# A change to a kernel

A Trainium2 kernel in Tile for eight cores. Each change is traced through the code before it is run; then its result is given, and at the end why.

## The inputs

From the reference program:

~~~python
kernel_name = 'mk_adj_resnorm_d1_adj_r2_5202cc'
~~~

The reference program's inputs, by name, type and shape, before any split over the cores:

~~~text
x: bfloat16 [128, 128, 384]
adj: bfloat16 [128, 128, 128]
L0_gnn_wq: bfloat16 [384, 384]
L0_gnn_bq: bfloat16 [384]
L0_gnn_wk: bfloat16 [384, 384]
L0_gnn_bk: bfloat16 [384]
L0_gnn_wv: bfloat16 [384, 384]
L0_gnn_bv: bfloat16 [384]
L0_gnn_wo: bfloat16 [384, 384]
L0_gnn_bo: bfloat16 [384]
L0_gnn_w1: bfloat16 [384, 1536]
L0_gnn_b1: bfloat16 [1536]
L0_gnn_w2: bfloat16 [1536, 384]
L0_gnn_b2: bfloat16 [384]
L0_gnn_alpha1: bfloat16 [384]
L0_gnn_gamma1: bfloat16 [384]
L0_gnn_alpha2: bfloat16 [384]
L0_gnn_gamma2: bfloat16 [384]
~~~

## The kernel

This version passes the check below.

~~~python
from concourse import bass, mybir
from concourse.libnrt import (
    PhysicalAddress,
    get_dma_mask_from_physical,
    logical_to_physical_core_id,
)
from concourse.masks import make_identity
BF = mybir.dt.bfloat16
F32 = mybir.dt.float32
ACTF = mybir.ActivationFunctionType
ALU = mybir.AluOpType
AX = mybir.AxisListType
ENG = mybir.EngineType
NB = 16
G = 4
NG = NB // G
NL = 2
D = 384
H = 8
DH = 48
FF = 1536
KT = 3
FT = 12
SCALE = DH**-0.5
ROOT_D = D**0.5
def input_shard_spec():
    return {}
def _phys(logical, node):
    return logical_to_physical_core_id(logical, node, trn_type="TRN2")
def kernel(tc, ins, outs):
    nc = tc.nc
    V, S, P, T = nc.vector, nc.scalar, nc.gpsimd, nc.tensor
    out = outs[0]
    w = {k[7:]: v for k, v in ins.items() if k.startswith("L0_gnn_")}
    x_in, adj_in = ins["x"], ins["adj"]
    import contextlib
    with contextlib.ExitStack() as es:
        cst = es.enter_context(tc.sbuf_pool(name="cst", bufs=1))
        big = es.enter_context(tc.sbuf_pool(name="big", bufs=2))
        wk2 = es.enter_context(tc.sbuf_pool(name="wk2", bufs=2))
        sm = es.enter_context(tc.sbuf_pool(name="sm", bufs=8))
        ps = es.enter_context(tc.psum_pool(name="ps", bufs=8))
        def bank():
            return ps.tile([128, 512], F32, name="bank")
        def half(tile):
            return tile[:].bitcast(BF)
        rx = cst.tile([128, 7, NL, D], BF, name="rx")
        dpool = es.enter_context(tc.tile_pool(name="dpool", bufs=1, space=bass.MemoryType.DRAM))
        rxd = dpool.tile([7, NB - NL, 128, D], BF, name="rxd")
        res = cst.tile([128, NB, D], BF, name="res")
        x_all = cst.tile([128, NB, D], BF, name="x_all")
        adj_all = cst.tile([128, NB, 128], BF, name="adj_all")
        ident = cst.tile([128, 128], BF, name="ident")
        pid = nc.sync.partition_id()
        def load_x(lo, hi):
            nc.sync.dma_start(out=x_all[:, lo:hi, :],
                              in_=x_in[bass.ds(pid * NB + lo, hi - lo)].rearrange("b p d -> p b d"))
        def load_adj(lo, hi):
            nc.sync.dma_start(out=adj_all[:, lo:hi, :],
                              in_=adj_in[bass.ds(pid * NB + lo, hi - lo)].rearrange("b p d -> p b d"))
        def wload(name, kt, n, eng):
            t = cst.tile([128, kt, n], BF, name=name + "_sb")
            eng.dma_start(out=t[:], in_=w[name].rearrange("(k p) n -> p k n", p=128))
            return t
        vec = cst.tile([28, 128], BF, name="vec")
        V.memset(vec[:], 0.0)
        V.memset(vec[0:1, :].rearrange("o (g c) -> o g c", c=32)[:, :, :16], 1.0)
        warm = cst.tile([128, 512], BF, name="warm")
        V.memset(warm[:], 0.0)
        wqd = wload("wq", KT, D, nc.scalar)
        for i, nme in enumerate(("bq", "bk")):
            lo = 22 + 3 * i
            nc.scalar.dma_start(out=vec[lo : lo + 2, :].rearrange("t (g c) -> t g c", c=32),
                                in_=w[nme].rearrange("(t g e) -> t g e", t=2, e=DH)[:, :, :32])
            nc.scalar.dma_start(out=vec[lo + 2 : lo + 3, :].rearrange("o (g j c) -> o g j c", j=2, c=16),
                                in_=w[nme].rearrange("(o j g e) -> o g j e", o=1, j=2, e=DH)[:, :, :, 32:])
        make_identity(nc, ident[:])
        load_x(0, 2)
        load_x(2, 4)
        wkd = wload("wk", KT, D, nc.sync)
        load_adj(0, 4)
        wv = wload("wv", KT, D, nc.sync)
        for i, nme in enumerate(("alpha1", "gamma1", "bv")):
            P.dma_start(out=vec[13 + 3 * i : 16 + 3 * i, :], in_=w[nme].rearrange("(t c) -> t c", c=128))
        P.dma_start(out=vec[1:13, :], in_=w["b1"].rearrange("(t c) -> t c", c=128))
        wo = wload("wo", KT, D, nc.sync)
        def bcast(name):
            t = cst.tile([128, D], BF, name=name + "_b")
            nc.sync.dma_start(out=t[:], in_=w[name][:].partition_broadcast(128))
            return t
        bo_b = bcast("bo")
        load_x(4, 8)
        load_adj(4, 8)
        al1_b = bcast("alpha1")
        ga1_b = bcast("gamma1")
        b2_b = bcast("b2")
        w1 = wload("w1", KT, FF, nc.sync)
        w2 = wload("w2", FT, D, nc.sync)
        al2_b = bcast("alpha2")
        ga2_b = bcast("gamma2")
        for g in range(2, NG):
            load_x(g * G, g * G + G)
            load_adj(g * G, g * G + G)
        mhalf = cst.tile([128, 1], F32, name="mhalf")
        V.memset(mhalf[:], -0.5)
        tick = cst.tile([128, 1], F32, name="tick")
        S.activation(tick[:], mhalf[:], ACTF.Exp)
        wps = bank()
        for _ in range(9):
            T.matmul(wps[:], warm[:, :128], warm[:], start=True, stop=True)
        wqp = cst.tile([128, KT, 3, 128], BF, name="wqp")
        wkp = cst.tile([128, KT, 3, 128], BF, name="wkp")
        def permute(wp, wd):
            src = wd[:].rearrange("p k (h e) -> p k h e", e=DH)
            V.tensor_copy(wp[:, :, 0:2, :].rearrange("p k t (g c) -> p k (t g) c", c=32), src[:, :, :, :32])
            dst = wp[:, :, 2, :].rearrange("p k (g j c) -> p k g j c", j=2, c=16)
            for j in range(2):
                V.tensor_copy(dst[:, :, :, j, :], src[:, :, 4 * j : 4 * j + 4, 32:])
        vtb = cst.tile([128, 28], BF, name="vtb")
        vt = cst.tile([128, 28], F32, name="vt")
        modd = cst.tile([128, 1], F32, name="modd")
        bqs = cst.tile([128, 3], F32, name="bqs")
        def consts_vt():
            tp = bank()
            T.transpose(half(tp)[:, :28], vec[:], ident[:28, :28])
            V.tensor_copy(vtb[:], half(tp)[:, :28])
            V.tensor_copy(vt[:], half(tp)[:, :28])
        def consts_qk():
            tp = bank()
            T.transpose(half(tp)[:, :28], vec[:], ident[:28, :28])
            V.tensor_copy(vt[:, 22:28], half(tp)[:, 22:28])
            V.tensor_copy(vt[:, 0:1], half(tp)[:, 0:1])
            V.tensor_scalar(out=bqs[:], in0=vt[:, 22:25], scalar1=SCALE, scalar2=None, op0=ALU.mult)
            V.tensor_scalar(out=modd[:], in0=vt[:, 0:1], scalar1=-1.0, scalar2=1.0, op0=ALU.mult, op1=ALU.add)
        bo_c = cst.tile([128, D], F32, name="bo_c")
        b1c = cst.tile([128, FT], F32, name="b1c")
        gb_b = cst.tile([128, D], BF, name="gb_b")
        al2_f = cst.tile([128, D], F32, name="al2_f")
        def consts_late():
            tp = bank()
            T.transpose(half(tp)[:, :28], vec[:], ident[:28, :28])
            V.tensor_copy(vtb[:, 1:22], half(tp)[:, 1:22])
            V.tensor_copy(vt[:, 1:22], half(tp)[:, 1:22])
            p = bank()
            for k in range(KT):
                T.matmul(p[:, :D], vtb[:, 19 + k : 20 + k].to_broadcast([128, 128]), wo[:, k, :],
                         start=k == 0, stop=k == KT - 1)
            V.tensor_add(bo_c[:], p[:, :D], bo_b[:])
            V.tensor_add(gb_b[:], ga1_b[:], b2_b[:])
        def consts_ffn():
            p2 = bank()
            for f in range(FT):
                for k in range(KT):
                    T.matmul(p2[:, f : f + 1], w1[:, k, f * 128 : (f + 1) * 128], vtb[:, 16 + k : 17 + k],
                             start=k == 0, stop=k == KT - 1)
            V.tensor_add(b1c[:], vt[:, 1:13], p2[:, :FT])
            for k in range(KT):
                V.tensor_scalar(out=w1[:, k, :], in0=w1[:, k, :], scalar1=vt[:, 13 + k : 14 + k], scalar2=None,
                                op0=ALU.mult)
            V.tensor_scalar(out=al2_f[:], in0=al2_b[:], scalar1=ROOT_D, scalar2=None, op0=ALU.mult)
        def inv_root(dst, src, eps):
            P.tensor_scalar(out=dst[:], in0=src, scalar1=eps, scalar2=None, op0=ALU.add)
            P.tensor_tensor(out=dst[:], in0=dst[:], in1=mhalf[:], op=ALU.pow)
        st = {}
        rl_all = cst.tile([128, NB, H], F32, name="rl_all")
        et_all = cst.tile([128, NB, 128], BF, name="et_all")
        vs = []
        for i in range(8):
            v = cst.tile([128, H, DH + 1], BF, name=f"v{i}")
            P.memset(v[:, :, DH : DH + 1], 1.0)
            vs.append(v)
        def stage_ax(g, k):
            d = st.setdefault(g, {})
            if k == 0:
                d["xT"] = big.tile([128, KT, 512], BF, name="xT")
                d["qT"] = big.tile([128, 3, 512], BF, name="qT")
                d["kT"] = big.tile([128, 4, 512], BF, name="kT")
                d["x1T"] = big.tile([128, KT, 512], BF, name="x1T")
            tp = bank()
            for b in range(G):
                T.transpose(half(tp)[:, b * 128 : (b + 1) * 128], x_all[:, g * G + b, k * 128 : (k + 1) * 128],
                            ident[:])
            V.tensor_copy(d["xT"][:, k, :], half(tp)[:, :512])
        def stage_aj(g):
            tp = bank()
            for b in range(G):
                T.transpose(half(tp)[:, b * 128 : (b + 1) * 128], adj_all[:, g * G + b, :], ident[:])
            S.activation(et_all[:, g * G : (g + 1) * G, :].rearrange("p b k -> p (b k)"), half(tp)[:, :512], ACTF.Exp)
        def stage_aq(g, t):
            d = st[g]
            p = bank()
            for k in range(KT):
                T.matmul(p[:], wqp[:, k, t, :], d["xT"][:, k, :], start=k == 0, stop=k == KT - 1)
            S.activation(d["qT"][:, t, :], p[:], ACTF.Identity, bias=bqs[:, t : t + 1], scale=SCALE)
        def stage_ak(g, t):
            d = st[g]
            p = bank()
            for k in range(KT):
                T.matmul(p[:], wkp[:, k, t, :], d["xT"][:, k, :], start=k == 0, stop=k == KT - 1)
            bias = vt[:, 25 + t : 26 + t]
            if t < 2:
                V.tensor_scalar(out=d["kT"][:, t, :], in0=p[:], scalar1=bias, scalar2=None, op0=ALU.add)
            else:
                V.tensor_scalar(out=d["kT"][:, 2, :], in0=p[:], scalar1=bias, scalar2=vt[:, 0:1], op0=ALU.add,
                                op1=ALU.mult)
                V.tensor_scalar(out=d["kT"][:, 3, :], in0=p[:], scalar1=bias, scalar2=modd[:], op0=ALU.add,
                                op1=ALU.mult)
        def stage_av(g, b):
            p = bank()
            for k in range(KT):
                T.matmul(p[:, :D], st[g]["xT"][:, k, b * 128 : (b + 1) * 128], wv[:, k, :], start=k == 0,
                         stop=k == KT - 1)
            S.activation(vs[(g * G + b) % 8][:, :, :DH], p[:, :D].rearrange("p (h c) -> p h c", c=DH), ACTF.Copy)
        bt = {}
        def stage_b1(i0):
            d = st[i0 // G]
            sp = [bank() for _ in range(4)]
            for b in range(2):
                cs = slice((i0 + b) % G * 128, ((i0 + b) % G + 1) * 128)
                for j in range(2):
                    for g in range(4):
                        r = slice(32 * g, 32 * g + 32)
                        o = sp[g][:, (b * 2 + j) * 128 : (b * 2 + j + 1) * 128]
                        T.matmul(o, d["kT"][r, j, cs], d["qT"][r, j, cs], start=True, stop=False,
                                 tile_position=(32 * g, 0))
                    for g in range(4):
                        r = slice(32 * g, 32 * g + 32)
                        o = sp[g][:, (b * 2 + j) * 128 : (b * 2 + j + 1) * 128]
                        T.matmul(o, d["kT"][r, 2 + j, cs], d["qT"][r, 2, cs], start=False, stop=True,
                                 tile_position=(32 * g, 0))
            pe = wk2.tile([128, 4, 2, 2, 128], BF, name="pe")
            for g in range(4):
                S.activation(pe[:, g].rearrange("p b j q -> p (b j q)"), sp[g][:], ACTF.Exp)
            for b in range(2):
                pr = wk2.tile([128, 4, 2, 128], BF, name="pr", bufs=4)
                bt[i0 + b] = {"pr": pr}
                V.tensor_tensor(out=pr[:], in0=pe[:, :, b],
                                in1=et_all[:, i0 + b, :].unsqueeze(1).unsqueeze(1).to_broadcast([128, 4, 2, 128]),
                                op=ALU.mult)
        def stage_b2a(i):
            e = bt[i]
            e["xb"] = xb = wk2.tile([128, D], F32, name="xb", bufs=4)
            P.tensor_tensor(out=xb[:], in0=x_all[:, i, :], in1=bo_c[:], op=ALU.add)
            cx = bank()
            v = vs[i % 8]
            for h in range(H):
                T.matmul(cx[:, h * 49 : (h + 1) * 49], e["pr"][:, h % 4, h // 4, :], v[:, h, :],
                         start=True, stop=True)
            c3 = cx[:, : H * 49].rearrange("p (h c) -> p h c", c=49)
            rl = rl_all[:, i, :]
            V.reciprocal(rl, c3[:, :, DH])
            e["cxn"] = cxn = wk2.tile([128, H, DH], BF, name="cxn")
            V.tensor_tensor(out=cxn[:], in0=c3[:, :, :DH], in1=rl.unsqueeze(2).to_broadcast([128, H, DH]), op=ALU.mult)
        def stage_b2b(i):
            e = bt[i]
            ct = bank()
            cf = e["cxn"][:].rearrange("p h c -> p (h c)")
            for k in range(KT):
                T.transpose(half(ct)[:, k * 128 : (k + 1) * 128], cf[:, k * 128 : (k + 1) * 128], ident[:])
            e["cT"] = cT = wk2.tile([128, D], BF, name="cT")
            V.tensor_copy(cT[:], half(ct)[:, :D])
        def stage_b3(i):
            e = bt[i]
            ao = bank()
            for k in range(KT):
                T.matmul(ao[:, :D], e["cT"][:, k * 128 : (k + 1) * 128], wo[:, k, :], start=k == 0, stop=k == KT - 1)
            r = wk2.tile([128, D], F32, name="r")
            V.tensor_tensor(out=r[:], in0=ao[:, :D], in1=e["xb"][:], op=ALU.add)
            sq = wk2.tile([128, D], BF, name="sq")
            ss = sm.tile([128, 1], F32, name="ss")
            S.activation(sq[:], r[:], ACTF.Square, accum_out=ss[:])
            rs = sm.tile([128, 1], F32, name="rs")
            inv_root(rs, ss[:], 1e-6 * D)
            e["rn"] = rn = wk2.tile([128, D], BF, name="rn")
            P.tensor_scalar(out=rn[:], in0=r[:], scalar1=rs[:], scalar2=ROOT_D, op0=ALU.mult, op1=ALU.mult)
        def stage_b4(i):
            e, d = bt.pop(i), st[i // G]
            cs = slice(i % G * 128, (i % G + 1) * 128)
            rt = bank()
            for k in range(KT):
                T.transpose(half(rt)[:, k * 128 : (k + 1) * 128], e["rn"][:, k * 128 : (k + 1) * 128], ident[:])
            V.tensor_copy(d["x1T"][:, :, cs], half(rt)[:, :D].rearrange("p (k q) -> p k q", k=KT))
            rr = wk2.tile([128, D], BF, name="rr", bufs=12)
            d["rr", i] = rr
            P.tensor_tensor(out=rr[:], in0=e["rn"][:], in1=al1_b[:], op=ALU.mult)
            P.tensor_tensor(out=rr[:], in0=rr[:], in1=gb_b[:], op=ALU.add)
        def stage_c(g, f):
            d = st[g]
            if f == 0:
                d["hT"] = big.tile([128, FT, 512], BF, name="hT")
            p = bank()
            for k in range(KT):
                T.matmul(p[:], w1[:, k, f * 128 : (f + 1) * 128], d["x1T"][:, k, :], start=k == 0, stop=k == KT - 1)
            S.activation(d["hT"][:, f, :], p[:], ACTF.Silu, bias=b1c[:, f : f + 1])
        def stage_d(i):
            d = st[i // G]
            cs = slice(i % G * 128, (i % G + 1) * 128)
            y = bank()
            for f in range(FT):
                T.matmul(y[:, :D], d["hT"][:, f, cs], w2[:, f, :], start=f == 0, stop=f == FT - 1)
            xg = wk2.tile([128, D], BF, name="xg")
            V.tensor_tensor(out=xg[:], in0=x_all[:, i, :], in1=ga2_b[:], op=ALU.add)
            s = wk2.tile([128, D], F32, name="s")
            V.tensor_tensor(out=s[:], in0=y[:, :D], in1=d["rr", i][:], op=ALU.add)
            sq = wk2.tile([128, D], BF, name="sq")
            ss = sm.tile([128, 1], F32, name="ss")
            S.activation(sq[:], s[:], ACTF.Square, accum_out=ss[:])
            rs = sm.tile([128, 1], F32, name="rs")
            inv_root(rs, ss[:], 1e-6 * D)
            z = wk2.tile([128, D], BF, name="z")
            V.scalar_tensor_tensor(out=z[:], in0=s[:], scalar=rs[:], in1=al2_f[:], op0=ALU.mult, op1=ALU.mult)
            u = wk2.tile([128, D], BF, name="u")
            V.tensor_tensor(out=u[:], in0=z[:], in1=xg[:], op=ALU.add)
            bs = sm.tile([128, 6], F32, name="bs")
            V.bn_stats(out=bs[:], in_=u[:])
            mv = sm.tile([128, 2], F32, name="mv")
            V.bn_aggr(out=mv[:], in_=bs[:])
            rs3 = sm.tile([128, 1], F32, name="rs3")
            inv_root(rs3, mv[:, 1:2], 1e-5)
            V.tensor_scalar(out=res[:, i, :], in0=u[:], scalar1=mv[:, 0:1], scalar2=rs3[:], op0=ALU.subtract,
                            op1=ALU.mult)
        chunks = [(0, 4), (4, 8), (8, 12), (12, 14), (14, 16)]
        def landing(r, lo, hi):
            if lo >= NB - NL:
                return rx[:, r, lo - NB + NL : hi - NB + NL, :]
            return rxd[r, lo:hi].rearrange("b p d -> p b d")
        def landed(lo, hi):
            return rx[:, :, lo - NB + NL : hi - NB + NL, :] if lo >= NB - NL else rxd[:, lo:hi]
        def send(cc, c):
            lo, hi = chunks[c]
            for arm in tc.SwitchCoreId([ENG.Pool], n=256):
                rank, node = arm.logical % 8, arm.node_id_4
                base = arm.logical - rank
                if rank:
                    dst = _phys(base, node)
                    pa = PhysicalAddress.from_phys(dst, node_id=node)
                    cc.remote_dma(landing(rank - 1, lo, hi), res[:, lo:hi, :], remote_sem=cc.sems[c], pid=pa.pnc,
                                  routing_id=pa.rid, dma_engine_mask=get_dma_mask_from_physical(int(arm) % 128, dst))
                else:
                    n = sum(bin(get_dma_mask_from_physical(_phys(base + r, node), int(arm) % 128)).count("1")
                            for r in range(1, 8))
                    cc.wait_entry_barrier(synchronizes=[])
                    cc.wait_inc(cc.sems[c], n, acquire=[landed(lo, hi)])
        def store(c):
            lo, hi = chunks[c]
            for arm in tc.SwitchCoreId([ENG.SP], n=256):
                if arm.logical % 8 == 0:
                    nc.sync.dma_start(out=out[lo:hi].rearrange("b p d -> p b d"), in_=res[:, lo:hi, :])
                    for r in range(1, 8):
                        nc.sync.dma_start(out=out[r * NB + lo : r * NB + hi].rearrange("b p d -> p b d"),
                                          in_=landing(r - 1, lo, hi))
        with tc.collective(replica_groups=[list(range(8))], shared_outs=[rx[:], rxd[:]], sems=len(chunks)) as cc:
            send_after = {hi - 1: c for c, (lo, hi) in enumerate(chunks)}
            def dd(i):
                if 0 <= i < NB:
                    stage_d(i)
                    if i in send_after:
                        send(cc, send_after[i])
            with contextlib.nullcontext():
                for k in range(KT):
                    stage_ax(0, k)
                permute(wqp, wqd)
                consts_qk()
                permute(wkp, wkd)
                for t in range(3):
                    stage_aq(0, t)
                    stage_ak(0, t)
                stage_aj(0)
                for b in range(G):
                    stage_av(0, b)
                A = [("x", 0), ("x", 1), ("x", 2), ("j",), ("k", 0), ("q", 0), ("k", 1), ("q", 1), ("k", 2), ("q", 2),
                     ("v", 0), ("v", 1), ("v", 2), ("v", 3)]
                fa = {"x": stage_ax, "j": stage_aj, "k": stage_ak, "q": stage_aq, "v": stage_av}
                slot_a = [2, 2, 1, 1, 1, 1, 1, 1, 1, 1, 1, 1]
                for g in range(NG + 2):
                    units = list(A) if g + 1 < NG else []
                    def next_a():
                        if units:
                            u = units.pop(0)
                            fa[u[0]](g + 1, *u[1:])
                    if g < NG:
                        stage_b1(g * G)
                    dd((g - 2) * G + 2)
                    if g < NG:
                        stage_b1(g * G + 2)
                    dd((g - 2) * G + 3)
                    if g == 0:
                        consts_late()
                    if g == 1:
                        consts_ffn()
                    for s in range(FT):
                        if 0 <= g - 1 < NG:
                            stage_c(g - 1, s)
                        if g < NG:
                            for n in range(G):
                                i, o = g * G + n, s - 2 * n
                                if o == 0:
                                    stage_b2a(i)
                                if o == 1:
                                    stage_b2b(i)
                                if o == 2:
                                    stage_b3(i)
                                if o == 5:
                                    stage_b4(i)
                        for _ in range(slot_a[s]):
                            next_a()
                    dd((g - 1) * G)
                    dd((g - 1) * G + 1)
            for c in range(len(chunks)):
                store(c)
~~~

## The check

Each version is built for the chip and then run in the instruction-level simulator with its race detector on. The run must end, and the outputs must be finite and agree with the reference within bounds. A version can fail by a data race, a semaphore race, a deadlock, NaN or inf, wrong values, a read of memory that it has not written, or a refusal by the build. The simulator fills memory that was never written with NaN and refuses most reads of bytes that still belong to an earlier tile. Tile gives a tile its slot at its first write; tiles of one tag take their slots in the order in which the code first writes them, while other ready work may be reordered; a deadlock over slots is found when the kernel is built. The race detector takes semaphore waits and drains, with what follows from them, as order. Queue order serves between TensorE's matmuls and transposes, except in the row-tile case below; on another engine it does not order a compute instruction's write after an earlier compute instruction's read, whatever the distance. It also counts as data races, when nothing orders them, two engines on one PSUM bank and 32-partition quadrant, reads included; two matmuls from different row tiles of one tiling mode into one bank and quadrant; and two Pool instructions in which different Q7 cores both read or both write the same 16 partitions, the cores being counted from each operand's start partition. A wait on an engine's compute instruction covers its earlier compute instructions. Most reads of SBUF or PSUM bytes last written under another tensor's name are refused, padding included.

## Change 1, to the kernel above

~~~diff
--- before.py
+++ after.py
@@ -80,9 +80,7 @@
         wkd = wload("wk", KT, D, nc.sync)
         load_adj(0, 4)
         wv = wload("wv", KT, D, nc.sync)
-        for i, nme in enumerate(("alpha1", "gamma1", "bv")):
-            P.dma_start(out=vec[13 + 3 * i : 16 + 3 * i, :], in_=w[nme].rearrange("(t c) -> t c", c=128))
-        P.dma_start(out=vec[1:13, :], in_=w["b1"].rearrange("(t c) -> t c", c=128))
+        nc.sync.dma_start(out=vec[19:22, :], in_=w["bv"].rearrange("(t c) -> t c", c=128))
         wo = wload("wo", KT, D, nc.sync)
         def bcast(name):
             t = cst.tile([128, D], BF, name=name + "_b")
@@ -91,16 +89,20 @@
         bo_b = bcast("bo")
         load_x(4, 8)
         load_adj(4, 8)
+        nc.sync.dma_start(out=vec[13:16, :], in_=w["alpha1"].rearrange("(t c) -> t c", c=128))
+        nc.sync.dma_start(out=vec[16:19, :], in_=w["gamma1"].rearrange("(t c) -> t c", c=128))
+        nc.sync.dma_start(out=vec[1:13, :], in_=w["b1"].rearrange("(t c) -> t c", c=128))
         al1_b = bcast("alpha1")
         ga1_b = bcast("gamma1")
         b2_b = bcast("b2")
         w1 = wload("w1", KT, FF, nc.sync)
+        load_x(8, 12)
+        load_adj(8, 12)
         w2 = wload("w2", FT, D, nc.sync)
         al2_b = bcast("alpha2")
         ga2_b = bcast("gamma2")
-        for g in range(2, NG):
-            load_x(g * G, g * G + G)
-            load_adj(g * G, g * G + G)
+        load_x(12, 16)
+        load_adj(12, 16)
         mhalf = cst.tile([128, 1], F32, name="mhalf")
         V.memset(mhalf[:], -0.5)
         tick = cst.tile([128, 1], F32, name="tick")
@@ -120,11 +122,6 @@
         vt = cst.tile([128, 28], F32, name="vt")
         modd = cst.tile([128, 1], F32, name="modd")
         bqs = cst.tile([128, 3], F32, name="bqs")
-        def consts_vt():
-            tp = bank()
-            T.transpose(half(tp)[:, :28], vec[:], ident[:28, :28])
-            V.tensor_copy(vtb[:], half(tp)[:, :28])
-            V.tensor_copy(vt[:], half(tp)[:, :28])
         def consts_qk():
             tp = bank()
             T.transpose(half(tp)[:, :28], vec[:], ident[:28, :28])
@@ -139,15 +136,17 @@
         def consts_late():
             tp = bank()
             T.transpose(half(tp)[:, :28], vec[:], ident[:28, :28])
-            V.tensor_copy(vtb[:, 1:22], half(tp)[:, 1:22])
-            V.tensor_copy(vt[:, 1:22], half(tp)[:, 1:22])
+            V.tensor_copy(vtb[:, 19:22], half(tp)[:, 19:22])
             p = bank()
             for k in range(KT):
                 T.matmul(p[:, :D], vtb[:, 19 + k : 20 + k].to_broadcast([128, 128]), wo[:, k, :],
                          start=k == 0, stop=k == KT - 1)
             V.tensor_add(bo_c[:], p[:, :D], bo_b[:])
-            V.tensor_add(gb_b[:], ga1_b[:], b2_b[:])
         def consts_ffn():
+            tp = bank()
+            T.transpose(half(tp)[:, :28], vec[:], ident[:28, :28])
+            V.tensor_copy(vtb[:, 1:19], half(tp)[:, 1:19])
+            V.tensor_copy(vt[:, 1:19], half(tp)[:, 1:19])
             p2 = bank()
             for f in range(FT):
                 for k in range(KT):
@@ -280,7 +279,7 @@
             for k in range(KT):
                 T.transpose(half(rt)[:, k * 128 : (k + 1) * 128], e["rn"][:, k * 128 : (k + 1) * 128], ident[:])
             V.tensor_copy(d["x1T"][:, :, cs], half(rt)[:, :D].rearrange("p (k q) -> p k q", k=KT))
-            rr = wk2.tile([128, D], BF, name="rr", bufs=12)
+            rr = wk2.tile([128, D], BF, name="rr", bufs=14)
             d["rr", i] = rr
             P.tensor_tensor(out=rr[:], in0=e["rn"][:], in1=al1_b[:], op=ALU.mult)
             P.tensor_tensor(out=rr[:], in0=rr[:], in1=gb_b[:], op=ALU.add)
@@ -368,29 +367,31 @@
                 stage_aj(0)
                 for b in range(G):
                     stage_av(0, b)
-                A = [("x", 0), ("x", 1), ("x", 2), ("j",), ("k", 0), ("q", 0), ("k", 1), ("q", 1), ("k", 2), ("q", 2),
-                     ("v", 0), ("v", 1), ("v", 2), ("v", 3)]
                 fa = {"x": stage_ax, "j": stage_aj, "k": stage_ak, "q": stage_aq, "v": stage_av}
-                slot_a = [2, 2, 1, 1, 1, 1, 1, 1, 1, 1, 1, 1]
+                slot_a = {2: [("k", 0)], 4: [("q", 0)], 5: [("k", 1)], 7: [("q", 1)], 8: [("k", 2)], 10: [("q", 2)]}
                 for g in range(NG + 2):
-                    units = list(A) if g + 1 < NG else []
-                    def next_a():
-                        if units:
-                            u = units.pop(0)
-                            fa[u[0]](g + 1, *u[1:])
+                    def next_a(*units):
+                        if g + 1 < NG:
+                            for u in units:
+                                fa[u[0]](g + 1, *u[1:])
+                    next_a(("j",))
                     if g < NG:
                         stage_b1(g * G)
-                    dd((g - 2) * G + 2)
+                    next_a(("x", 0), ("x", 1), ("x", 2))
                     if g < NG:
                         stage_b1(g * G + 2)
-                    dd((g - 2) * G + 3)
+                    next_a(("v", 0), ("v", 1), ("v", 2), ("v", 3))
                     if g == 0:
                         consts_late()
                     if g == 1:
                         consts_ffn()
                     for s in range(FT):
+                        if g == 0 and s == 3:
+                            V.tensor_add(gb_b[:], ga1_b[:], b2_b[:])
                         if 0 <= g - 1 < NG:
                             stage_c(g - 1, s)
+                        if s % 3 == 0:
+                            dd((g - 2) * G + s // 3)
                         if g < NG:
                             for n in range(G):
                                 i, o = g * G + n, s - 2 * n
@@ -400,11 +401,8 @@
                                     stage_b2b(i)
                                 if o == 2:
                                     stage_b3(i)
-                                if o == 5:
+                                if o == 4:
                                     stage_b4(i)
-                        for _ in range(slot_a[s]):
-                            next_a()
-                    dd((g - 1) * G)
-                    dd((g - 1) * G + 1)
+                        next_a(*slot_a.get(s, []))
             for c in range(len(chunks)):
                 store(c)
~~~

### Trace

1. Hunks in order.
 - Loads: four `P.dma_start` calls into `vec` become `nc.sync.dma_start` calls. bv goes to rows 19:22, alpha1 to 13:16, gamma1 to 16:19, b1 to 1:13. `load_x`/`load_adj` for (8,12) move ahead of `w2`, and (12,16) follows `ga2_b`.
 - `consts_vt` is removed.
 - `consts_late` copies only `vtb[:, 19:22]`. `consts_ffn` gains a transpose bank and copies of columns 1:19 into `vtb` and `vt`. `gb_b` moves to g=0, s=3.
 - Tag `rr` goes from 12 to 14 slots.
 - Main loop: "j", "x" and "v" units move around the two `stage_b1` calls, and "k"/"q" go to fixed s. `stage_d` runs at s = 0, 3, 6, 9 of iteration g for group g-2, and `stage_b4` moves from o=5 to o=4.

2. Are all rows of `vec` still filled? The old loads gave alpha1 row 13, gamma1 row 16, bv row 19, and 1:13 for b1. The new lines give the same rows, the scalar queue writes 22:28, and row 0 comes from a memset. Sources `(t c)` with c=128 have shapes [3,128] and [12,128], which match. These are plain same-dtype copies, so HWDGE may carry them; the Trainium skill's DMA page ties cast and accumulate to GpSimd. The reads are `T.transpose(half(tp)[:, :28], vec[:], ...)`, all traced after these DMAs, so Tile's dependency tracking gives each a wait on DMA completion.

3. Do the loads still cover everything? x: (0,2), (2,4), (4,8), (8,12), (12,16). adj: (0,4), (4,8), (8,12), (12,16). All 16 batches are present once. Every destination is a `cst` tile with its own slot, so the sync queue never waits for a slot there.

4. Who writes each column of `vt` and `vtb` before it is read?
 - `consts_qk` writes `vt[:, 22:28]` and `vt[:, 0:1]`. `stage_ak` reads 25+t and column 0, and `bqs` reads 22:25.
 - `consts_late` reads `vtb[:, 19+k]`, which is 19..21, just written by `V.tensor_copy(vtb[:, 19:22], ...)`.
 - `consts_ffn` reads `vtb[:, 16+k]` (16..18), `vt[:, 1:13]` and `vt[:, 13+k]` (13..15), all inside the new 1:19 copies traced first.
 - `vt[:, 19:22]` is now unwritten. A search finds no reader: the first index above 18 is 22.
 - PSUM reads at column 19 start at byte 38, a multiple of 2, which the Trainium skill's PSUM page allows for reads. The transpose width of 28 is even and unit step, so its pairs are aligned words.

5. Is `gb_b` ready for its reader? `V.tensor_add(gb_b[:], ga1_b[:], b2_b[:])` is traced at g=0, s=3. `stage_b4` needs o = s-2n = 4, so batch 0 reaches it at s=4. The write comes one trip earlier, and the new o=4 does not overtake it. The other `b4` calls are at s=6, 8, 10, all below 12.

6. Does b4 at o=4 follow its producer? For n=0, `b3` is at s=2 and `b4` at s=4. For n=3, `b3` is at s=8 and `b4` at s=10. The `rn` tag has 2 slots: b3(0) at s=2, b3(1) at s=4, b3(2) at s=6, which reuses the slot read by b4(0) at s=4. At s=4 the n loop runs b4(0) before b3(1). `cxn` and `cT` keep their earlier order. `x1T(g)` is complete by s=10 of iteration g, and `stage_c(g, 0)` reads it in iteration g+1.

7. Does `stage_d` find its operands?
 - At g=2, s=0, 3, 6, 9 the indices are 0, 1, 2, 3; at g=3 they are 4..7; at g=5 they are 12..15. For g<2 they are negative and `dd` skips them. All 16 run once.
 - `hT(g-2)` was filled by `stage_c(g-2, 0..11)` in iteration g-1.
 - In iteration g, `stage_c(g-1, 0)` first writes hT(g-1) into the slot of hT(g-3), whose last `stage_d` was at s=9 of iteration g-1. Two slots are enough, with no wait pointing forward in code.
 - `al2_f` is written at g=1 by `consts_ffn`.

8. Can `rr` deadlock? Iteration g opens with groups g-2 and g-1 live, 8 tiles. At s=4, d of two batches has run and one b4 is added: 7. At s=6 the third d precedes the b4: 7. At s=8 it is 8, at s=10 it is 8 again (d at s=9 first). Fourteen slots never fill.

9. Space. Two more `rr` slots add 1536 bytes.
 - `cst` sums to about 92.9 KB: rx 10752, res and x_all 12288 each, w1 and w2 9216 each, four weights 9216, v tiles 6272, the rest small.
 - `big` is 25600 × 2 = 51200.
 - `wk2` is 50176 with fourteen `rr`.
 - `sm` is about 1.3 KB.
 The total is near 195.6 KB, against about 212,800 bytes usable, leaving about 17 KB.

10. The moved units.
 - `stage_aj(g+1)` now runs before `stage_ax(g+1, 0)` creates `st[g+1]`, but `stage_aj` never touches `st`. It writes `et_all` of group g+1, while `stage_b1` reads group g: disjoint.
 - `stage_ax` precedes the four "v" units, which read `xT`. "k" at s=2, 5, 8 and "q" at s=4, 7, 10 make all six, before b1 of iteration g+1.
 - `xT(g+1)` takes the slot of xT(g-1), last read in iteration g-2. kT(g+1) takes that of kT(g-1), last read by b1 in iteration g-1.
 - `vs[((g+1)*4+b) % 8]` held group g-1, last read by b2a at s=6 of iteration g-1. Only `[:, :, :DH]` is overwritten, so the ones column stays.
 - `x1T(g+1)` is first written in iteration g+1, after `stage_c(g-1, 11)` in iteration g.

11. PSUM. Iteration g takes 1 bank for "j", 4 for b1, 3 for "x", then 4 again. The ninth needs one of these eight released, for example the "j" bank, released after the `Exp` that waits for nothing later. The row-tile matmuls in `stage_b1` are unchanged, one bank per row group. A bank passing to "x" or "v" is released by its ScalarE reader, which waits for the matmuls. `p2` in `consts_ffn` completes each column before the next `start`, so clearing the bank's bits harms no open sum.
 - w1 scaling follows the `p2` matmuls that read it, and Tile orders that write after read.

12. Collective. `send_after` fires at i = 3, 7, 11, 13, 15, each after `stage_d(i)` wrote `res`. Semaphore `cc.sems[c]`, counts and `landed` are untouched. Rank 0's Pool waits on peers, and peers wait on rank 0 only for the entry barrier, which nothing here moves behind the waits. The removed Pool DMAs carried no explicit wait.

13. Weighing: no fault was found. The riskiest new access is the read of `gb_b` at s=4 together with the split `vt`/`vtb` fills. It is closed by `if g == 0 and s == 3:` and by the 1:19 copies ahead of `p2`. The remaining doubt is a scheduler-level slot or Pool-order cycle that the printed code does not show. The forecast is that the version passes.

Verdict before the run: it passes the check (chance of passing: 92 in 100).

### Result

The version passed the check.

## Why change 1 passed

A near version read memory that it had not written, or went out of bounds:

~~~text
concourse.bass_interp.WorkerFailure: Worker process crashed during simulation: 1 (exit code 1), 2 (exit code 1), 3 (exit code 1), 4 (exit code 1), 5 (exit code 1), 6 (exit code 1), 7 (exit code 1), 8 (exit code 1)
Worker 1 raised RuntimeError: Attempt to read data for sbuf tensor gb_b_191 (id: 35) accessed memory that's uninitialized
(The other workers' errors are in this exception's `raised`, and on stderr.)
~~~

From that version to this one:

~~~diff
--- before.py
+++ after.py
@@ -148,5 +148,4 @@
             V.tensor_copy(vtb[:, 1:19], half(tp)[:, 1:19])
             V.tensor_copy(vt[:, 1:19], half(tp)[:, 1:19])
-            V.tensor_add(gb_b[:], ga1_b[:], b2_b[:])
             p2 = bank()
             for f in range(FT):
@@ -388,4 +387,6 @@
                         consts_ffn()
                     for s in range(FT):
+                        if g == 0 and s == 3:
+                            V.tensor_add(gb_b[:], ga1_b[:], b2_b[:])
                         if 0 <= g - 1 < NG:
                             stage_c(g - 1, s)
~~~

The place most easily broken is `gb_b`. The change takes `V.tensor_add(gb_b[:], ga1_b[:], b2_b[:])` out of `consts_late`, while `stage_b4` reads the result in `P.tensor_tensor(out=rr[:], in0=rr[:], in1=gb_b[:], op=ALU.add)`. With `if o == 4` and `o = s - 2 * n`, batch 0 reaches that read at g=0, s=4. `if g == 0 and s == 3:` places the add one trip earlier, after the loads of `ga1_b` and `b2_b`, so the read has a traced write to wait for.

The near version had the add in `consts_ffn`, called under `if g == 1`. The four `stage_b4` calls of g=0, at s=4, 6, 8 and 10, then come before any write of `gb_b`. Tile orders a read after the writes traced before it, and here there was none. The message names exactly this: `sbuf tensor gb_b_191` "accessed memory that's uninitialized". The rule is the checker's, that unwritten memory may as a rule not be read.

The other split fills hold too: `vtb[:, 19:22]` is written in `consts_late` before its matmuls, and columns 1:19 of `vtb` and `vt` are written in `consts_ffn` ahead of `p2`, `b1c` and the scaling of `w1`.

On a chip. No chip run of this version is shown, and a pass in the simulator leaves that open.

The trace in hindsight. Step 5 decided it: add at s=3, first read at s=4.

Step 11 is false in 'A bank passing to "x" or "v" is released by its ScalarE reader': a "v" bank may follow one of the "x" banks, which `V.tensor_copy` reads.

Step 12 is false in "Rank 0's Pool waits on peers", as far as it means `cc.wait_inc`. That call by default executes nothing and holds no engine; later accesses of `landed(lo, hi)`, here the reads in `store`, wait for the count. How the entry barrier waits is not printed.

The pass settles, for the check, step 13's doubt about a slot or Pool-order cycle.

To carry over. When the write of a constant tile is moved into a later stage of an unrolled loop, find the first trip that reads it, with any changed offset such as `o == 4`, and check that the write is traced before that trip.
